# A change to a kernel

A Trainium2 kernel in raw Bass. Each change is traced through the code before it is run; then its result is given, and at the end why.

## The inputs

The reference program's inputs, by name, type and shape:

~~~text
x: float32 [128, 64, 128]
ctx_1024: float32 [128, 64, 128]
mask_1xS2_if1: int32 [1, 64]
L0_xattn_ln1_g: float32 [128]
L0_xattn_ln1_b: float32 [128]
L0_xattn_w_qkv: float32 [384, 128]
L0_xattn_w_prj1: float32 [128, 128]
L0_xattn_b_prj1: float32 [128]
L0_xattn_ln2_g: float32 [128]
L0_xattn_ln2_b: float32 [128]
L0_xattn_w_q: float32 [128, 128]
L0_xattn_w_kv: float32 [256, 128]
L0_xattn_w_prj2: float32 [128, 128]
L0_xattn_b_prj2: float32 [128]
L0_xattn_ln3_g: float32 [128]
L0_xattn_ln3_b: float32 [128]
L0_xattn_w_fc1: float32 [512, 128]
L0_xattn_b_fc1: float32 [512]
L0_xattn_w_fc2: float32 [128, 512]
L0_xattn_b_fc2: float32 [128]
L1_xattn_norm_w: float32 [128]
L1_xattn_Wq: float32 [128, 128]
L1_xattn_Wkv: float32 [256, 128]
L1_xattn_Wo: float32 [128, 128]
L2_xattn_Wqkv: float32 [128, 384]
L2_xattn_Wo1: float32 [128, 128]
L2_xattn_bo1: float32 [128]
L2_xattn_g1: float32 [128]
L2_xattn_b1: float32 [128]
L2_xattn_Wq: float32 [128, 128]
L2_xattn_Wk: float32 [128, 128]
L2_xattn_Wv: float32 [128, 128]
L2_xattn_Wo2: float32 [128, 128]
L2_xattn_bo2: float32 [128]
L2_xattn_g2: float32 [128]
L2_xattn_b2: float32 [128]
L2_xattn_W1: float32 [128, 512]
L2_xattn_bf1: float32 [512]
L2_xattn_W2: float32 [512, 128]
L2_xattn_bf2: float32 [128]
L2_xattn_g3: float32 [128]
L2_xattn_b3: float32 [128]
L3_xattn_Wqkv: float32 [128, 384]
L3_xattn_bqkv: float32 [384]
L3_xattn_Wos: float32 [128, 128]
L3_xattn_bos: float32 [128]
L3_xattn_Wq: float32 [128, 128]
L3_xattn_bq: float32 [128]
L3_xattn_Wkv: float32 [128, 256]
L3_xattn_bkv: float32 [256]
L3_xattn_Woc: float32 [128, 128]
L3_xattn_boc: float32 [128]
L3_xattn_W1: float32 [128, 512]
L3_xattn_b1: float32 [512]
L3_xattn_W2: float32 [512, 128]
L3_xattn_b2: float32 [128]
~~~

## The kernel

This version passes the check below. Parts that the changes do not touch are left out, as marked.

~~~python
from contextlib import ExitStack
import numpy as np
import concourse.bass as bass
from concourse import mybir
F32 = mybir.dt.float32
BF16 = mybir.dt.bfloat16
I32 = mybir.dt.int32
ALU = mybir.AluOpType
ACT = mybir.ActivationFunctionType
AX_X = mybir.AxisListType.X
P = 128
SEQS, LEN, DIM = 128, 64, 128
HEADS, HD = 16, 8
HID = 512
PAIRS = SEQS * LEN // P
STREAMS = 8
ROUNDS = PAIRS // STREAMS
LAYERS = 7
PER_ROUND = LAYERS * STREAMS
QUADS, SLOTS = 4, 4
HALVES = 2
HCH = HID // P
PRE = 2
UP, DOWN = 3, 5
SCALE = float(HD) ** -0.5
MASKED = -1e30
L0_SELF, L0_CROSS, L1_CROSS, L2_SELF, L2_CROSS, L3_SELF, L3_CROSS = range(LAYERS)
CROSS = {L0_CROSS, L1_CROSS, L2_CROSS, L3_CROSS}
PRE_NORM = {L0_SELF: 1e-5, L0_CROSS: 1e-5, L1_CROSS: 1e-6, L3_SELF: 1e-6, L3_CROSS: 1e-6}
POST_NORM = {L2_SELF: (0, 1e-5), L2_CROSS: (1, 1e-5)}
MLP = {L0_CROSS: 0, L2_CROSS: 1, L3_CROSS: 2}
MLP_PRE_NORM = {L0_CROSS: 1e-5, L3_CROSS: 1e-6}
MLP_POST_NORM = {L2_CROSS: (2, 1e-6)}
GELU = {L0_CROSS: ACT.Gelu, L2_CROSS: ACT.Gelu, L3_CROSS: ACT.Gelu_apprx_tanh}
Q_BIAS = {L0_SELF, L0_CROSS, L3_SELF, L3_CROSS}
K_BIAS = {L0_SELF, L3_SELF, L3_CROSS}
MASK = {L0_SELF: 0, L2_SELF: 1, L2_CROSS: 2}
ROW_SCALE = {L2_SELF: 0, L2_CROSS: 1}
def layer_of(j):
    return (j % PER_ROUND) // STREAMS
class Norm:
    def __init__(self, sb, name, steps, root):
        self.stats = sb(f"{name}_stats", [P, 2, 6])
        self.mean_var = sb(f"{name}_mean_var", [P, 2, 2])
        self.mean_sq = sb(f"{name}_mean_sq", [P, 2])
        self.var_eps = sb(f"{name}_var_eps", [P, 2])
        self.rstd = sb(f"{name}_rstd", [P, 2])
        self.normed = sb(f"{name}_normed", [P, 2, DIM])
        self.steps, self.root = steps, root
class Signal:
    def __init__(self, sem, per_layer):
        self.sem = sem
        self.per_layer = [per_layer.get(layer, 0) if isinstance(per_layer, dict) else per_layer
                          for layer in range(LAYERS)]
        self.round = STREAMS * sum(self.per_layer)
    def at(self, r, j, m=None):
        full, rest = divmod(j, PER_ROUND)
        before = full * self.round + sum(self.per_layer[layer_of(i)] for i in range(rest))
        return r * self.round + (before + (self.per_layer[layer_of(j)] if m is None else m))
def build(nc, a, out):
    ctx = ExitStack()
    with ctx:
        def sb(name, shape, dt=F32):
            return ctx.enter_context(nc.sbuf_tensor(name, shape, dt))
        def sem(name):
            return ctx.enter_context(nc.semaphore(name))
        def signal(name, per_layer=1):
            return Signal(sem(name), per_layer)
# ... lines 69 to 81 left out
        w_2 = sb("w_2", [P, len(MLP), HCH, DIM])
        b_q = sb("b_q", [P, LAYERS])
        b_k = sb("b_k", [P, LAYERS])
        b_v = sb("b_v", [P, LAYERS])
# ... lines 86 to 92 left out
        mask_bias = sb("mask_bias", [P, 3, LEN], BF16)
        row_scale = sb("row_scale", [P, 2])
        raw = sb("raw", [P, 20, DIM])
        raw_t = sb("raw_t", [P, 8, DIM])
        vecs = sb("vecs", [P, 8])
        b_v_wide = sb("b_v_wide", [P, 3, P])
        valid = sb("valid", [P, LEN])
        x_in = sb("x_in", [P, STREAMS, DIM])
        ctx_in = sb("ctx_in", [P, STREAMS, DIM])
        x = sb("x", [P, STREAMS, DIM])
        x_bias = sb("x_bias", [P, STREAMS, DIM])
        ctx_t = sb("ctx_t", [P, STREAMS, 2, 2, LEN])
        q_quads = sb("q_quads", [P, STREAMS, QUADS, P])
        k_slots = sb("k_slots", [P, STREAMS, SLOTS, P])
        v_ones = sb("v_ones", [P, STREAMS, 2, HEADS // 2, 32])
        row_max = sb("row_max", [P, HALVES, 8])
        scaled_max = sb("scaled_max", [P, HALVES, 8])
        shifted = sb("shifted", [P, HALVES, 512])
        probs = sb("probs", [P, HALVES, 4, P])
        pv_sb = sb("pv_sb", [P, HALVES, P])
        recip = sb("recip", [P, HEADS])
        attn = sb("attn", [P, DIM])
        attn_t = sb("attn_t", [P, P])
        minus_half = sb("minus_half", [P, 1])
        h_t = sb("h_t", [P, 2, 2, LEN])
# ... lines 118 to 122 left out
        def bank(name):
            return ctx.enter_context(nc.psum_tensor(name, [P, 512], F32))
# ... lines 125 to 130 left out
        ps_hidden = [bank("ps_hidden"), ps_q]
        first_in = sem("first_in")
        first_in_pool = sem("first_in_pool")
        consts_in_pool = sem("consts_in_pool")
        consts_in = sem("consts_in")
        setup_mem = sem("setup_mem")
        setup_pe = sem("setup_pe")
        setup_dve = sem("setup_dve")
        first = {L0_SELF: 1}
        x_loaded = [signal(f"x_loaded{s}") for s in range(STREAMS)]
        ctx_loaded = [signal(f"ctx_loaded{s}") for s in range(STREAMS)]
        stored = [signal(f"stored{s}") for s in range(STREAMS)]
        scores_ready = signal("scores_ready", HALVES)
        scores_t_ready = signal("scores_t_ready", HALVES)
        pv_ready = signal("pv_ready")
        pv_t_ready = signal("pv_t_ready")
        attn_t_ready = signal("attn_t_ready")
        y_ready = signal("y_ready")
        mlp_t_ready = signal("mlp_t_ready", {n: 1 for n in MLP})
        hidden_ready = signal("hidden_ready", {n: 1 for n in MLP})
        mlp_y_ready = signal("mlp_y_ready", {n: 1 for n in MLP})
        h_t_ready = signal("h_t_ready")
        ctx_t_ready = signal("ctx_t_ready", first)
        q_ready = signal("q_ready")
        k_ready = signal("k_ready")
        v_ready = signal("v_ready")
        max_done = signal("max_done", {n: 4 if n in ROW_SCALE else 2 for n in range(LAYERS)})
        shifted_ready = signal("shifted_ready", HALVES)
        recip_done = signal("recip_done")
        attn_ready = signal("attn_ready")
# ... lines 161 to 164 left out
        mlp_post_steps = signal("mlp_post_steps", {n: 3 for n in MLP_POST_NORM})
        pre_steps = signal("pre_steps", {n: 3 if n == L1_CROSS else 2 for n in PRE_NORM})
        rope_steps = signal("rope_steps", {L1_CROSS: 4})
        rope_ready = signal("rope_ready", {L1_CROSS: 1})
        k_slots_ready = signal("k_slots_ready")
        probs_ready = signal("probs_ready", HALVES)
        pv_copied = signal("pv_copied")
        attn_t_copied = signal("attn_t_copied")
        mlp_t_copied = signal("mlp_t_copied", {n: 1 for n in MLP})
        gelu_ready = signal("gelu_ready", {n: 1 for n in MLP})
        h_t_copied = signal("h_t_copied")
        ctx_t_copied = signal("ctx_t_copied", first)
        q_quads_ready = signal("q_quads_ready")
        v_ready_sb = signal("v_ready_sb")
        post_rstd = signal("post_rstd", {n: 4 for n in POST_NORM})
        mlp_rstd = signal("mlp_rstd", {n: 2 for n in MLP_PRE_NORM})
        mlp_post_rstd = signal("mlp_post_rstd", {n: 4 for n in MLP_POST_NORM})
        post_x_ready = signal("post_x_ready", {n: 1 for n in POST_NORM})
        mlp_post_x_ready = signal("mlp_post_x_ready", {n: 1 for n in MLP_POST_NORM})
        h_ready = signal("h_ready", {n: 1 for n in PRE_NORM})
        mlp_h_ready = signal("mlp_h_ready", {n: 1 for n in MLP_PRE_NORM})
        pre_rstd = signal("pre_rstd", {n: 1 if n == L1_CROSS else 2 for n in PRE_NORM})
        pre_norm = Norm(sb, "pre", pre_steps, pre_rstd)
        mlp_norm = Norm(sb, "mlp", mlp_steps, mlp_rstd)
        post_norm = Norm(sb, "post", post_steps, post_rstd)
# ... lines 190 to 195 left out
        def rounds(eng, phase):
            for j in range(-PRE - 1, STREAMS - 1):
                phase(0, j)
            with eng.Fori(0, ROUNDS - 1) as r:
                for j in range(STREAMS - 1, STREAMS - 1 + PER_ROUND):
                    phase(r, j)
            for j in range(STREAMS - 1, PER_ROUND + STREAMS - 1):
                phase(ROUNDS - 1, j)
        def exists(r, j):
            return not isinstance(r, int) or 0 <= PER_ROUND * r + j < PER_ROUND * ROUNDS
        def latest(r, j):
            return min(j, PER_ROUND * (ROUNDS - r) - 1) if isinstance(r, int) else j
        def has_mlp(r, j):
            return exists(r, j) and layer_of(j) in MLP
        def pre_source(j):
            return (x_in if layer_of(j) == L0_SELF else x)[:, j % STREAMS, :]
        def load_count(r, j):
            return r * 16 + (16 * (j // PER_ROUND) + 16)
        def first_round(r, j):
            return isinstance(r, int) and PER_ROUND * r + j < STREAMS
        def residual_read(r, j):
            if layer_of(j) in POST_NORM:
                return post_steps.sem, post_steps.at(r, j, 1)
            return x_ready.sem, x_ready.at(r, j)
        def mlp_residual_read(r, j):
            if layer_of(j) in MLP_POST_NORM:
                return mlp_post_steps.sem, mlp_post_steps.at(r, j, 1)
            return mlp_x_ready.sem, mlp_x_ready.at(r, j)
        def last_x_signal(layer):
            if layer in MLP:
                return mlp_post_x_ready if layer in MLP_POST_NORM else mlp_x_ready
            return attention_x_signal(layer)
        def attention_x_signal(layer):
            return post_x_ready if layer in POST_NORM else x_ready
        def col(name, lo=0):
            return a[name][lo:lo + P].unsqueeze(1)
        def row(name):
            return a[name].unsqueeze(0).to_broadcast([P, DIM])
        def chunks(name, n):
            return a[name].rearrange("(n p) c -> p n c", p=P) if n > 1 else a[name]
# ... lines 236 to 248 left out
        N_FIRST = len(loads)
        loads += [
# ... lines 251 to 261 left out
            (w_2[:, 1, :, :], chunks("L2_xattn_W2", 4)), (w_2[:, 2, :, :], chunks("L3_xattn_W2", 4)),
            (b_q[:, 5:6], col("L3_xattn_bqkv")), (b_k[:, 5:6], col("L3_xattn_bqkv", 128)),
            (b_v[:, 5:6], col("L3_xattn_bqkv", 256)), (b_q[:, 6:7], col("L3_xattn_bq")),
            (b_k[:, 6:7], col("L3_xattn_bkv")), (b_v[:, 6:7], col("L3_xattn_bkv", 128)),
            (b_o_rows[:, 0, :], row("L0_xattn_b_prj1")), (b_o_rows[:, 1, :], row("L0_xattn_b_prj2")),
# ... lines 267 to 278 left out
        N_LOADS = len(loads)
        def load_constants(eng, which):
            for n in range(which, N_LOADS, 3):
                done = (first_in_pool if n < N_FIRST else consts_in_pool) if which == 2 else \
                       (first_in if n < N_FIRST else consts_in)
                eng.dma_start(*loads[n]).then_inc(done, 16)
        pool_first, pool_all = len(range(2, N_FIRST, 3)), len(range(2, N_LOADS, 3))
        def wait_first_loads(eng):
            eng.wait_ge(first_in, 16 * (N_FIRST - pool_first))
            eng.wait_ge(first_in_pool, 16 * pool_first)
        def wait_other_loads(eng):
            eng.wait_ge(consts_in, 16 * (N_LOADS - N_FIRST - (pool_all - pool_first)))
            eng.wait_ge(consts_in_pool, 16 * (pool_all - pool_first))
        scaled_to = [(w_q[:, 0, :], 0), (w_k[:, 0, :], 0), (w_v[:, 0, :], 0), (w_q[:, 1, :], 2)] + \
                    [(w_1[:, 0, c * P:(c + 1) * P], 4) for c in range(HCH)] + [(w_q[:, 2, :], 6)]
        copied_to = [w_o[:, 0, :], w_o[:, 1, :], w_k[:, 1, :], w_v[:, 1, :], w_k[:, 2, :], w_v[:, 2, :],
                     w_o[:, 2, :]] + [w_2[:, 0, c, :] for c in range(HCH)]
        setup_banks = [ps_scores[0], ps_scores[1], ps_scores_t, ps_post, ps_pre]
        def setup_psum(n):
            return setup_banks[n // 4][:, (n % 4) * P:(n % 4 + 1) * P]
        N_MEM = 8
        STORED_0 = 1
        with nc.Block() as block:
            @block.sync
            def _(sp):
                load_constants(sp, 0)
                def load(n, s):
                    sp.dma_start(x_in[:, s, :], x_dram[bass.ds(n, 1), :, :].rearrange("n p c -> (n p) c")
                                 if not isinstance(n, int) else x_dram[n]).then_inc(x_loaded[s].sem, 16)
                    sp.dma_start(ctx_in[:, s, :], ctx_dram[bass.ds(n, 1), :, :].rearrange("n p c -> (n p) c")
                                 if not isinstance(n, int) else ctx_dram[n]).then_inc(ctx_loaded[s].sem, 16)
                def store(r, n, s):
                    sp.wait_ge(mlp_x_ready.sem, mlp_x_ready.at(r, PER_ROUND - STREAMS + s))
                    sp.dma_start(out_dram[bass.ds(n, 1), :, :].rearrange("n p c -> (n p) c")
                                 if not isinstance(n, int) else out_dram[n], x[:, s, :]).then_inc(stored[s].sem, 16)
                for s in range(STREAMS):
                    load(s, s)
                with sp.Fori(0, ROUNDS - 1) as r:
                    pair = [sp.snap(STREAMS * r + k) for k in range(2 * STREAMS)]
                    sp.wait_ge(h_ready.sem, h_ready.at(r, STREAMS - 1))
                    sp.wait_ge(x_bias_ready.sem, x_bias_ready.at(r, STREAMS - 1))
                    sp.wait_ge(ctx_t_ready.sem, ctx_t_ready.at(r, STREAMS - 1))
                    for s in range(STREAMS):
                        load(pair[STREAMS + s], s)
                    for s in range(STREAMS):
                        store(r, pair[s], s)
                for s in range(STREAMS):
                    store(ROUNDS - 1, PAIRS - STREAMS + s, s)
                for s in range(STREAMS):
                    sp.wait_ge(stored[s].sem, 16 * ROUNDS + STORED_0)
            @block.gpsimd
            def _(pool):
                load_constants(pool, 2)
                pool.memset(v_ones[:, :, :, :, 0:16], 0.0).then_inc(setup_mem, 1)
                pool.memset(b_o_rows[:, L1_CROSS, :], 0.0).then_inc(setup_mem, 1)
                pool.memset(minus_half[:, :], -0.5).then_inc(setup_mem, 1)
                wait_other_loads(pool)
                pool.wait_ge(setup_dve, SETUP_DVE)
                def inverse_root(r, j, norm, m=None):
                    b = j % 2
                    pool.wait_ge(norm.steps.sem, norm.steps.at(r, j, m))
                    pool.tensor_tensor(norm.rstd[:, b:b + 1], norm.var_eps[:, b:b + 1], minus_half[:, :],
                                       ALU.pow).then_inc(norm.root.sem, 1)
                def normalised(r, j, norm, src, rms=False):
                    b = j % 2
                    if not rms:
                        pool.tensor_tensor(norm.normed[:, b, :], src, norm.mean_var[:, b, 0:1]
                                           .to_broadcast([P, DIM]), ALU.subtract).then_inc(norm.root.sem, 1)
                        src = norm.normed[:, b, :]
                    pool.wait_ge(norm.root.sem, norm.root.at(r, j, 1 if rms else 2))
                    return pool.tensor_tensor(norm.normed[:, b, :], src, norm.rstd[:, b:b + 1]
                                              .to_broadcast([P, DIM]), ALU.mult)
                def pre_norm_end(r, j):
                    layer = layer_of(j)
                    if layer in PRE_NORM:
                        inverse_root(r, j, pre_norm)
                        normalised(r, j, pre_norm, pre_source(j), rms=layer == L1_CROSS) \
                            .then_inc(h_ready.sem, 1)
                def mlp_norm_end(r, j):
                    if layer_of(j) in MLP_PRE_NORM:
                        inverse_root(r, j, mlp_norm)
                        normalised(r, j, mlp_norm, x[:, j % STREAMS, :]).then_inc(mlp_h_ready.sem, 1)
                def post_norm_end(r, j, norm, which, ready):
                    s, g, b = j % STREAMS, which[0], j % 2
                    inverse_root(r, j, norm, 3)
                    normalised(r, j, norm, x[:, s, :]).then_inc(norm.root.sem, 1)
                    pool.wait_ge(norm.root.sem, norm.root.at(r, j, 3))
                    pool.tensor_tensor(norm.normed[:, b, :], norm.normed[:, b, :], post_g[:, g, :],
                                       ALU.mult).then_inc(norm.root.sem, 1)
                    pool.wait_ge(norm.root.sem, norm.root.at(r, j, 4))
                    pool.tensor_tensor(x[:, s, :], norm.normed[:, b, :], post_b[:, g, :],
                                       ALU.add).then_inc(ready.sem, 1)
                def residual_end(r, j):
                    if layer_of(j) in POST_NORM:
                        post_norm_end(r, j, post_norm, POST_NORM[layer_of(j)], post_x_ready)
                def mlp_residual_end(r, j):
                    if layer_of(j) in MLP_POST_NORM:
                        post_norm_end(r, j, mlp_post_norm, MLP_POST_NORM[layer_of(j)], mlp_post_x_ready)
# ... lines 377 to 389 left out
                def mlp_bias(r, j):
                    layer, s = layer_of(j), j % STREAMS
                    done = attention_x_signal(layer)
                    pool.wait_ge(done.sem, done.at(r, j))
                    pool.tensor_tensor(x_bias[:, s, :], x[:, s, :], b_2_rows[:, MLP[layer], :],
                                       ALU.add).then_inc(mlp_x_bias_ready.sem, 1)
# ... lines 396 to 412 left out
            def _(act):
                load_constants(act, 1)
                wait_other_loads(act)
                act.wait_ge(setup_mem, N_MEM)
                act.wait_ge(setup_dve, SETUP_DVE)
                def copy_h_t(r, j):
                    act.wait_ge(h_t_ready.sem, h_t_ready.at(r, j))
                    nc.scalar.copy(h_t[:, :, :, :], ps_pre[:, P:2 * P].rearrange("p (b t) -> p b t", b=2)
                                   .unsqueeze(2).to_broadcast([P, 2, 2, LEN])).then_inc(h_t_copied.sem, 1)
                    if layer_of(j) == L0_SELF:
                        act.wait_ge(ctx_t_ready.sem, ctx_t_ready.at(r, j))
                        nc.scalar.copy(ctx_t[:, j % STREAMS, :, :, :], ps_pre[:, 0:P]
                                       .rearrange("p (b t) -> p b t", b=2).unsqueeze(2)
                                       .to_broadcast([P, 2, 2, LEN])).then_inc(ctx_t_copied.sem, 1)
                def copy_q(r, j):
                    layer, s = layer_of(j), j % STREAMS
                    if layer == L1_CROSS:
                        act.wait_ge(rope_ready.sem, rope_ready.at(r, j))
                        src = rope_qk[:, 0, :]
                    else:
                        act.wait_ge(q_ready.sem, q_ready.at(r, j))
                        src = ps_q[:, 0:P]
                    for g in range(QUADS):
                        rows = slice(32 * g, 32 * g + 32)
                        if layer in Q_BIAS:
                            ins = nc.scalar.activation(q_quads[rows, s, g, :], src[rows, :], ACT.Identity,
                                                       bias=b_q[rows, layer:layer + 1])
                        else:
                            ins = nc.scalar.copy(q_quads[rows, s, g, :], src[rows, :])
                    ins.then_inc(q_quads_ready.sem, 1)
                def copy_v(r, j):
                    s = j % STREAMS
                    act.wait_ge(v_ready.sem, v_ready.at(r, j))
                    for e in range(2):
                        rows = slice(64 * e, 64 * e + 64)
                        ins = nc.scalar.copy(
                            v_ones[rows, s, :, :, HD * e:HD * e + HD].rearrange("p b h d -> p (b h) d"),
                            ps_pre[rows, 256:512].rearrange("p (bh e d) -> p bh e d", e=2, d=HD)[:, :, e, :])
                    ins.then_inc(v_ready_sb.sem, 1)
                def copy_pv(r, j):
                    act.wait_ge(pv_ready.sem, pv_ready.at(r, j))
                    nc.scalar.copy(pv_sb[:, :, :], ps_post[:, 0:256].rearrange("p (u t) -> p u t", u=2)) \
                        .then_inc(pv_copied.sem, 1)
                def copy_attn_t(r, j):
                    act.wait_ge(attn_t_ready.sem, attn_t_ready.at(r, j))
                    nc.scalar.copy(attn_t[:, :], ps_post[:, 0:P]).then_inc(attn_t_copied.sem, 1)
                def copy_mlp_t(r, j):
                    act.wait_ge(mlp_t_ready.sem, mlp_t_ready.at(r, j))
                    nc.scalar.copy(mlp_h_t[:, :], ps_pre[:, 0:P]).then_inc(mlp_t_copied.sem, 1)
                def gelus(r, j):
                    layer = layer_of(j)
                    act.wait_ge(hidden_ready.sem, hidden_ready.at(r, j))
                    for c in range(HCH):
                        ins = nc.scalar.activation(gelu[:, j % 2, c, :], ps_hidden[j % 2][:, c * P:(c + 1) * P], GELU[layer],
                                                   bias=b_1[:, MLP[layer], c:c + 1])
                    ins.then_inc(gelu_ready.sem, 1)
                def exps(r, j, u):
                    act.wait_ge(scores_t_ready.sem, scores_t_ready.at(r, j, u + 1))
                    nc.scalar.activation(probs[:, u, :, :], ps_scores_t[:, :]
                                         .rearrange("p (h t) -> p h t", h=4), ACT.Exp,
                                         scale=SCALE).then_inc(probs_ready.sem, 1)
                def phase(r, j):
                    core, post, pre = exists(r, j), exists(r, j - 1), exists(r, j + PRE)
                    up, odd = has_mlp(r, j - UP), (j - UP) % 2 == 1
                    if post:
# ... lines 478 to 482 left out
                    if pre:
                        copy_h_t(r, j + PRE)
                    if core:
                        exps(r, j, 0)
                    if post:
                        copy_attn_t(r, j - 1)
                    if pre and layer_of(j + PRE) != L1_CROSS:
                        copy_q(r, j + PRE)
                    if pre:
# ... lines 492 to 500 left out
            def _(pe):
# ... lines 502 to 515 left out
                pe.wait_ge(setup_dve, SETUP_DVE)
                pe.wait_ge(setup_mem, N_MEM)
                def bank_pre_free(r, j):
                    if exists(r, j - 1):
                        pe.wait_ge(v_ready_sb.sem, v_ready_sb.at(r, j - 1))
                    if has_mlp(r, j - PRE - UP):
                        pe.wait_ge(mlp_t_copied.sem, mlp_t_copied.at(r, j - PRE - UP))
                def pre_h(r, j):
                    layer, s = layer_of(j), j % STREAMS
                    if layer in PRE_NORM:
                        pe.wait_ge(h_ready.sem, h_ready.at(r, j))
                        src = pre_norm.normed[:, j % 2, :]
                    else:
                        done = last_x_signal(layer_of(j - STREAMS))
                        pe.wait_ge(done.sem, done.at(r, j - STREAMS))
                        src = x[:, s, :]
                    bank_pre_free(r, j)
                    nc.tensor.transpose(ps_pre[:, P:2 * P], src, ident[:, :]).then_inc(h_t_ready.sem, 1)
                    if layer == L0_SELF:
                        pe.wait_ge(ctx_loaded[s].sem, load_count(r, j))
                        pe.wait_ge(h_t_copied.sem, h_t_copied.at(r, j))
                        nc.tensor.transpose(ps_pre[:, 0:P], ctx_in[:, s, :], ident[:, :]) \
                            .then_inc(ctx_t_ready.sem, 1)
                def pre_qk(r, j):
                    layer, s = layer_of(j), j % STREAMS
                    pe.wait_ge(h_t_copied.sem, h_t_copied.at(r, j))
                    tokens = h_t[:, :, 0, :]
                    kv_tokens = ctx_t[:, s, :, 0, :] if layer in CROSS else tokens
                    if (j - PRE - 1 - UP) % 2 == 1 and has_mlp(r, j - PRE - 1 - UP):
                        pe.wait_ge(gelu_ready.sem, gelu_ready.at(r, j - PRE - 1 - UP))
                    ins = nc.tensor.matmul(ps_q[:, 0:P], w_q[:, layer, :], tokens, start=True, stop=True)
                    if layer == L1_CROSS:
                        ins = nc.tensor.matmul(ps_q[:, P:2 * P], w_q_rot[:, :], tokens, start=True, stop=True)
                    ins.then_inc(q_ready.sem, 1)
                    if has_mlp(r, j - PRE - DOWN):
                        pe.wait_ge(*mlp_residual_read(r, j - PRE - DOWN))
                    ins = nc.tensor.matmul(ps_k[:, 0:P], w_k[:, layer, :], kv_tokens, start=True, stop=True)
                    if layer == L1_CROSS:
                        ins = nc.tensor.matmul(ps_k[:, P:2 * P], w_k_rot[:, :], kv_tokens, start=True, stop=True)
                    ins.then_inc(k_ready.sem, 1)
                def pre_v(r, j):
                    layer, s = layer_of(j), j % STREAMS
                    if layer == L0_SELF:
                        pe.wait_ge(ctx_t_copied.sem, ctx_t_copied.at(r, j))
                    for b in range(2):
                        src = ctx_t[:, s, b, :, :] if layer in CROSS else h_t[:, b, :, :]
                        ins = nc.tensor.matmul(ps_pre[:, 256 + b * P:256 + (b + 1) * P],
                                               src.rearrange("p k t -> p (k t)"), w_v[:, layer, :],
                                               start=True, stop=True)
                    ins.then_inc(v_ready.sem, 1)
                def scores(r, j, u):
                    layer, s = layer_of(j), j % STREAMS
                    if u == 0:
                        pe.wait_ge(q_quads_ready.sem, q_quads_ready.at(r, j))
                        pe.wait_ge(k_slots_ready.sem, k_slots_ready.at(r, j))
                    for g in (2 * u, 2 * u + 1):
                        cols = slice((g % 2) * 256, (g % 2) * 256 + 256)
                        for b in range(2):
                            ins = nc.tensor.matmul(ps_scores[u][64 * b:64 * b + 64, cols],
                                                   q_quads[:, s, g, 64 * b:64 * b + 64],
                                                   k_slots[:, s, :, 64 * b:64 * b + 64],
                                                   start=True, stop=layer not in MASK)
                        if layer in MASK:
                            for b in range(2):
                                ins = nc.tensor.matmul(ps_scores[u][64 * b:64 * b + 64, cols],
                                                       ident_bf[:, 64 * b:64 * b + 64],
                                                       mask_bias[:, MASK[layer], :].unsqueeze(1)
                                                       .to_broadcast([P, SLOTS, LEN]),
                                                       start=False, stop=True)
                    ins.then_inc(scores_ready.sem, 1)
                def transposes(r, j, u):
                    pe.wait_ge(shifted_ready.sem, shifted_ready.at(r, j, u + 1))
                    if u:
                        pe.wait_ge(probs_ready.sem, probs_ready.at(r, j, u))
                    for h in range(4):
                        ins = nc.tensor.transpose(ps_scores_t[:, h * P:(h + 1) * P],
                                                  shifted[:, u, h * P:(h + 1) * P], ident[:, :])
                    ins.then_inc(scores_t_ready.sem, 1)
                def values(r, j, u):
                    s = j % STREAMS
                    if u == 0:
                        pe.wait_ge(v_ready_sb.sem, v_ready_sb.at(r, j))
# ... lines 598 to 600 left out
                    for b in range(2):
                        for h in range(4):
                            ins = nc.tensor.matmul(ps_post[32 * h:32 * h + 32, u * P + 64 * b:u * P + 64 * b + 64],
                                                   v_ones[:, s, b, 4 * u + h, :],
                                                   probs[:, u, h, 64 * b:64 * b + 64], start=True, stop=True)
                    if u == HALVES - 1:
                        ins.then_inc(pv_ready.sem, 1)
                def pv_t(r, j):
                    pe.wait_ge(pv_copied.sem, pv_copied.at(r, j))
                    for u in range(HALVES):
                        ins = nc.tensor.transpose(ps_post[:, 256 + u * P:256 + (u + 1) * P], pv_sb[:, u, :],
                                                  ident[:, :])
                    ins.then_inc(pv_t_ready.sem, 1)
                def attn_turn(r, j):
                    pe.wait_ge(attn_ready.sem, attn_ready.at(r, j))
                    nc.tensor.transpose(ps_post[:, 0:P], attn[:, :], ident[:, :]) \
                        .then_inc(attn_t_ready.sem, 1)
                def project(r, j):
                    pe.wait_ge(attn_t_copied.sem, attn_t_copied.at(r, j))
                    nc.tensor.matmul(ps_post[:, P:2 * P], attn_t[:, :], w_o[:, layer_of(j), :],
                                     start=True, stop=True).then_inc(y_ready.sem, 1)
                def mlp_turn(r, j):
                    layer, s = layer_of(j), j % STREAMS
                    if layer in MLP_PRE_NORM:
                        pe.wait_ge(mlp_h_ready.sem, mlp_h_ready.at(r, j))
                        src = mlp_norm.normed[:, j % 2, :]
                    else:
                        done = attention_x_signal(layer)
                        pe.wait_ge(done.sem, done.at(r, j))
                        src = x[:, s, :]
                    last_v = latest(r, j + UP + PRE - 1)
                    pe.wait_ge(v_ready_sb.sem, v_ready_sb.at(r, last_v))
                    nc.tensor.transpose(ps_pre[:, 0:P], src, ident[:, :]).then_inc(mlp_t_ready.sem, 1)
                def mlp_up(r, j):
                    pe.wait_ge(mlp_t_copied.sem, mlp_t_copied.at(r, j))
                    if j % 2 == 1:
                        last_q = latest(r, j + UP + PRE)
                        q_read = rope_ready if layer_of(last_q) == L1_CROSS else q_quads_ready
                        pe.wait_ge(q_read.sem, q_read.at(r, last_q))
                    for c in range(HCH):
                        ins = nc.tensor.matmul(ps_hidden[j % 2][:, c * P:(c + 1) * P],
                                               w_1[:, MLP[layer_of(j)], c * P:(c + 1) * P], mlp_h_t[:, :],
                                               start=True, stop=True)
                    ins.then_inc(hidden_ready.sem, 1)
                def mlp_down(r, j):
                    pe.wait_ge(gelu_ready.sem, gelu_ready.at(r, j))
                    last_k = latest(r, j + DOWN + PRE - 1)
                    pe.wait_ge(k_slots_ready.sem, k_slots_ready.at(r, last_k))
                    if not exists(r, j + DOWN + PRE - 1) and has_mlp(r, j - 1):
                        pe.wait_ge(*mlp_residual_read(r, j - 1))
                    for c in range(HCH):
                        ins = nc.tensor.matmul(ps_k[:, 256:384], gelu[:, j % 2, c, :], w_2[:, MLP[layer_of(j)], c, :],
                                               start=c == 0, stop=c == HCH - 1)
                    ins.then_inc(mlp_y_ready.sem, 1)
                def phase(r, j):
                    core, post, pre = exists(r, j), exists(r, j - 1), exists(r, j + PRE)
                    up, down, odd = has_mlp(r, j - UP), has_mlp(r, j - DOWN), (j - UP) % 2 == 1
                    if core:
                        scores(r, j, 0)
                    if post:
                        values(r, j - 1, 0)
                        values(r, j - 1, 1)
                    if core:
                        scores(r, j, 1)
                    if up:
                        mlp_turn(r, j - UP)
                    if post:
                        pv_t(r, j - 1)
                    if core:
                        transposes(r, j, 0)
                    if down:
                        mlp_down(r, j - DOWN)
                    if pre:
                        pre_h(r, j + PRE)
                    if up and not odd:
                        mlp_up(r, j - UP)
                    if post:
                        attn_turn(r, j - 1)
                    if pre:
                        pre_qk(r, j + PRE)
                        pre_v(r, j + PRE)
                    if post:
                        project(r, j - 1)
                    if core:
                        transposes(r, j, 1)
                    if up and odd:
                        mlp_up(r, j - UP)
                rounds(pe, phase)
            @block.vector
            def _(dve):
                v = nc.vector
                v.memset(q_quads[:, :, :, :], 0.0).then_inc(setup_mem, 1)
                for rows, one, zero in ((slice(0, 64), 16, 24), (slice(64, 128), 24, 16)):
                    v.memset(v_ones[rows, :, :, :, one:one + HD], 1.0).then_inc(setup_mem, 1)
                    v.memset(v_ones[rows, :, :, :, zero:zero + HD], 0.0).then_inc(setup_mem, 1)
                wait_first_loads(dve)
                for s in range(STREAMS):
                    v.memset(x[:, s, 0:1], 0.0).then_inc(stored[s].sem, STORED_0)
                done = [0]
                def step(ins):
                    done[0] += 1
                    ins.then_inc(setup_dve, 1)
                def settle():
                    dve.wait_ge(setup_dve, done[0])
                dve.wait_ge(setup_pe, 1)
                for n in range(8):
                    step(v.tensor_copy(raw_t[:, n, :], setup_psum(n)))
# ... lines 708 to 710 left out
                for n, dst in enumerate(copied_to):
                    step(v.tensor_copy(dst, setup_psum(len(scaled_to) + n)))
                dve.wait_ge(setup_pe, 2)
                wait_other_loads(dve)
                dve.wait_ge(setup_mem, N_MEM)
                step(v.tensor_copy(b_q[:, 0:1], ps_q[:, 0:1]))
                step(v.tensor_copy(b_k[:, 0:1], ps_q[:, 1:2]))
                step(v.tensor_copy(b_v[:, 0:1], ps_q[:, 2:3]))
                step(v.tensor_copy(b_q[:, 1:2], ps_q[:, 3:4]))
                step(v.tensor_tensor(b_1[:, 0, :], ps_q[:, 4:8], b_1[:, 0, :], ALU.add))
                settle()
# ... lines 722 to 724 left out
                for w, w_rot in ((w_q, w_q_rot), (w_k, w_k_rot)):
                    src = w[:, L1_CROSS, :].rearrange("p (h a d) -> p h a d", a=2, d=HD // 2)
                    dst = w_rot[:, :].rearrange("p (h a d) -> p h a d", a=2, d=HD // 2)
                    step(v.tensor_scalar(dst[:, :, 0, :], src[:, :, 1, :], -1.0, None, ALU.mult))
# ... lines 729 to 741 left out
                for i, src in enumerate((valid, mask_f)):
                    step(v.tensor_scalar(mask_bias[:, 1 + i, :], src[:, :], row_scale[:, i:i + 1], None,
                                         ALU.mult))
                dve.wait_ge(setup_pe, 3)
                for i, layer in enumerate((0, 5, 6)):
                    step(v.tensor_tensor(b_o_rows[:, layer, :], ps_k[:, i * P:(i + 1) * P],
# ... lines 748 to 750 left out
                def norm_begin(r, j, norm, src, eps, at=0, rms=False):
# ... lines 752 to 754 left out
                    v.bn_aggr(norm.mean_var[:, b, :], norm.stats[:, b, :]).then_inc(norm.steps.sem, 1)
                    dve.wait_ge(norm.steps.sem, norm.steps.at(r, j, at + 1))
                    var = norm.mean_var[:, b, 1:2]
                    if rms:
                        v.scalar_tensor_tensor(out=norm.mean_sq[:, b:b + 1], in0=norm.mean_var[:, b, 0:1],
                                               scalar=norm.mean_var[:, b, 0:1], in1=var,
                                               op0=ALU.mult, op1=ALU.add).then_inc(norm.steps.sem, 1)
                        dve.wait_ge(norm.steps.sem, norm.steps.at(r, j, at + 2))
                        var = norm.mean_sq[:, b:b + 1]
                    v.tensor_scalar(norm.var_eps[:, b:b + 1], var, eps, None, ALU.add) \
                        .then_inc(norm.steps.sem, 1)
                def post_norm_begin(r, j, norm, which):
                    dve.wait_ge(norm.steps.sem, norm.steps.at(r, j, 1))
                    norm_begin(r, j, norm, x[:, j % STREAMS, :], which[1], at=1)
                def pre_norm_begin(r, j):
                    layer, s = layer_of(j), j % STREAMS
                    if layer not in PRE_NORM:
                        return
                    if layer == L0_SELF:
                        dve.wait_ge(x_loaded[s].sem, load_count(r, j))
                    else:
                        before = last_x_signal(layer_of(j - STREAMS))
                        dve.wait_ge(before.sem, before.at(r, j - STREAMS))
                    norm_begin(r, j, pre_norm, pre_source(j), PRE_NORM[layer], rms=layer == L1_CROSS)
                def mlp_norm_begin(r, j):
                    if layer_of(j) in MLP_PRE_NORM:
                        dve.wait_ge(x_ready.sem, x_ready.at(r, j))
                        norm_begin(r, j, mlp_norm, x[:, j % STREAMS, :], MLP_PRE_NORM[layer_of(j)])
                def pre_k(r, j):
                    layer, s = layer_of(j), j % STREAMS
                    mask = slot_mask[:, :].unsqueeze(2).to_broadcast([P, SLOTS, P])
                    dve.wait_ge(k_ready.sem, k_ready.at(r, j))
                    src = ps_k[:, 0:P]
                    if layer == L1_CROSS:
                        dve.wait_ge(q_ready.sem, q_ready.at(r, j))
                        cos = rope_cos[:, :].unsqueeze(1).to_broadcast([P, 2, LEN])
                        sin = rope_sin[:, :].unsqueeze(1).to_broadcast([P, 2, LEN])
                        def two(t):
                            return t.rearrange("p (b t) -> p b t", b=2)
                        for i, ps in enumerate((ps_q, ps_k)):
                            v.tensor_tensor(two(rope_a[:, i, :]), two(ps[:, 0:P]), cos,
                                            ALU.mult).then_inc(rope_steps.sem, 1)
                            v.tensor_tensor(two(rope_b[:, i, :]), two(ps[:, P:2 * P]), sin,
                                            ALU.mult).then_inc(rope_steps.sem, 1)
                        dve.wait_ge(rope_steps.sem, rope_steps.at(r, j))
                        v.tensor_tensor(rope_qk[:, :, :], rope_a[:, :, :], rope_b[:, :, :],
                                        ALU.add).then_inc(rope_ready.sem, 1)
                        dve.wait_ge(rope_ready.sem, rope_ready.at(r, j))
                        src = rope_qk[:, 1, :]
                    src = src.unsqueeze(1).to_broadcast([P, SLOTS, P])
                    if layer in K_BIAS:
                        ins = v.scalar_tensor_tensor(out=k_slots[:, s, :, :], in0=src,
                                                     scalar=b_k[:, layer:layer + 1], in1=mask,
                                                     op0=ALU.add, op1=ALU.mult)
                    else:
                        ins = v.tensor_tensor(k_slots[:, s, :, :], src, mask, ALU.mult)
                    ins.then_inc(k_slots_ready.sem, 1)
                def shift(r, j, u):
                    layer = layer_of(j)
                    per_half = 2 if layer in ROW_SCALE else 1
                    heads = ps_scores[u][:, :].rearrange("p (h k) -> p h k", k=LEN)
                    dst = shifted[:, u, :].rearrange("p (h k) -> p h k", k=LEN)
                    dve.wait_ge(scores_ready.sem, scores_ready.at(r, j, u + 1))
                    v.tensor_reduce(row_max[:, u, :], heads, AX_X, ALU.max).then_inc(max_done.sem, 1)
                    dve.wait_ge(max_done.sem, max_done.at(r, j, per_half * u + 1))
                    if layer in ROW_SCALE:
                        scale = row_scale[:, ROW_SCALE[layer]:ROW_SCALE[layer] + 1]
                        v.tensor_scalar(scaled_max[:, u, :], row_max[:, u, :], scale, None,
                                        ALU.mult).then_inc(max_done.sem, 1)
                        dve.wait_ge(max_done.sem, max_done.at(r, j, per_half * u + 2))
                        ins = v.scalar_tensor_tensor(
                            out=dst, in0=heads, scalar=scale,
                            in1=scaled_max[:, u, :].unsqueeze(2).to_broadcast([P, 8, LEN]),
                            op0=ALU.mult, op1=ALU.subtract)
                    else:
                        ins = v.tensor_tensor(dst, heads, row_max[:, u, :].unsqueeze(2)
                                              .to_broadcast([P, 8, LEN]), ALU.subtract)
                    ins.then_inc(shifted_ready.sem, 1)
                def normalise(r, j):
                    dve.wait_ge(pv_t_ready.sem, pv_t_ready.at(r, j))
                    view = ps_post[:, 256:512].rearrange("p (h w e d) -> p h w e d", w=2, e=2, d=HD)
                    v.reciprocal(recip[:, :].rearrange("p (h e) -> p h e", e=2),
                                 view[:, :, 1, :, 0]).then_inc(recip_done.sem, 1)
                    dve.wait_ge(recip_done.sem, recip_done.at(r, j))
                    v.tensor_tensor(attn[:, :].rearrange("p (h e d) -> p h e d", e=2, d=HD), view[:, :, 0, :, :],
                                    recip[:, :].rearrange("p (h e) -> p h e", e=2).unsqueeze(3)
                                    .to_broadcast([P, HEADS // 2, 2, HD]), ALU.mult).then_inc(attn_ready.sem, 1)
                def residual(r, j):
                    layer, s = layer_of(j), j % STREAMS
                    dve.wait_ge(y_ready.sem, y_ready.at(r, j))
                    dve.wait_ge(x_bias_ready.sem, x_bias_ready.at(r, j))
                    if layer == L0_SELF:
                        dve.wait_ge(stored[s].sem, r * 16 + 16 * (j // PER_ROUND) + STORED_0)
                    after = post_steps if layer in POST_NORM else x_ready
                    v.tensor_tensor(x[:, s, :], ps_post[:, P:2 * P], x_bias[:, s, :],
                                    ALU.add).then_inc(after.sem, 1)
                    if layer in POST_NORM:
                        post_norm_begin(r, j, post_norm, POST_NORM[layer])
                def mlp_residual(r, j):
                    layer, s = layer_of(j), j % STREAMS
                    dve.wait_ge(mlp_y_ready.sem, mlp_y_ready.at(r, j))
                    dve.wait_ge(mlp_x_bias_ready.sem, mlp_x_bias_ready.at(r, j))
                    after = mlp_post_steps if layer in MLP_POST_NORM else mlp_x_ready
                    v.tensor_tensor(x[:, s, :], ps_k[:, 256:384], x_bias[:, s, :],
                                    ALU.add).then_inc(after.sem, 1)
                    if layer in MLP_POST_NORM:
                        post_norm_begin(r, j, mlp_post_norm, MLP_POST_NORM[layer])
                def phase(r, j):
                    core, post, pre = exists(r, j), exists(r, j - 1), exists(r, j + PRE)
                    down = has_mlp(r, j - DOWN)
                    if core:
                        shift(r, j, 0)
                    if post:
# ... lines 868 to 881 left out
SETUP_RAW_T = 8
SETUP_WIDE = SETUP_RAW_T + 9 + 11 + 5 + 3
SETUP_DVE = SETUP_WIDE + 4 + 4 + 6 + 3
def constants():
    c = np.arange(P)
    half = HD // 2
    inv_freq = (np.float32(1.0) / np.float32(10000.0) ** (np.arange(half, dtype=np.float32) / np.float32(half))).astype(np.float32)
    angle = (np.arange(LEN, dtype=np.float32)[None, :] * inv_freq[(c % half)][:, None]).astype(np.float32)
    return {
        "c_ident": np.eye(P, dtype=np.float32),
        "c_slot": ((c[:, None] // HD) % SLOTS == np.arange(SLOTS)[None, :]).astype(np.float32),
        "c_causal": ((c[:, None] % LEN) >= np.arange(LEN)[None, :]).astype(np.float32),
        "c_cos": np.cos(angle).astype(np.float32),
        "c_sin": np.sin(angle).astype(np.float32),
    }
def kernel(**inputs):
# ... lines 898 to 901 left out
    for name, value in {**inputs, **constants()}.items():
        value = np.ascontiguousarray(value)
        arrays[f"in_{name}"] = value
        aps[name] = nc.dram_tensor(f"in_{name}", value.shape, mybir.dt.from_np(value.dtype),
                                   kind="ExternalInput").ap()
    out = nc.dram_tensor("out_0", (SEQS, LEN, DIM), F32, kind="ExternalOutput").ap()
# ... lines 908 to 911 left out
~~~

## The check

Each version is built for the chip and then run in the instruction-level simulator with its race detector on. The run must end, and the outputs must be finite and agree with the reference within bounds. A version can fail by a data race, a semaphore race, a deadlock, NaN or inf, wrong values, a read of memory that it has not written, or a refusal by the build. The simulator fills memory that was never written with NaN and refuses most reads of bytes that still belong to an earlier tile.

## Change 1, to the kernel above

~~~diff
--- before.py
+++ after.py
@@ -102,7 +102,7 @@
         x = sb("x", [P, STREAMS, DIM])
         x_bias = sb("x_bias", [P, STREAMS, DIM])
         ctx_t = sb("ctx_t", [P, STREAMS, 2, 2, LEN])
-        q_quads = sb("q_quads", [P, STREAMS, QUADS, P])
+        q_rows = sb("q_rows", [P, STREAMS, P])
         k_slots = sb("k_slots", [P, STREAMS, SLOTS, P])
         v_ones = sb("v_ones", [P, STREAMS, 2, HEADS // 2, 32])
         row_max = sb("row_max", [P, HALVES, 8])
@@ -140,7 +140,7 @@
         x_loaded = [signal(f"x_loaded{s}") for s in range(STREAMS)]
         ctx_loaded = [signal(f"ctx_loaded{s}") for s in range(STREAMS)]
         stored = [signal(f"stored{s}") for s in range(STREAMS)]
-        scores_ready = signal("scores_ready", HALVES)
+        scores_ready = signal("scores_ready")
         scores_t_ready = signal("scores_t_ready", HALVES)
         pv_ready = signal("pv_ready")
         pv_t_ready = signal("pv_t_ready")
@@ -174,7 +174,7 @@
         gelu_ready = signal("gelu_ready", {n: 1 for n in MLP})
         h_t_copied = signal("h_t_copied")
         ctx_t_copied = signal("ctx_t_copied", first)
-        q_quads_ready = signal("q_quads_ready")
+        q_rows_ready = signal("q_rows_ready")
         v_ready_sb = signal("v_ready_sb")
         post_rstd = signal("post_rstd", {n: 4 for n in POST_NORM})
         mlp_rstd = signal("mlp_rstd", {n: 2 for n in MLP_PRE_NORM})
@@ -296,7 +296,7 @@
         setup_banks = [ps_scores[0], ps_scores[1], ps_scores_t, ps_post, ps_pre]
         def setup_psum(n):
             return setup_banks[n // 4][:, (n % 4) * P:(n % 4 + 1) * P]
-        N_MEM = 8
+        N_MEM = 7
         STORED_0 = 1
         with nc.Block() as block:
             @block.sync
@@ -432,14 +432,12 @@
                     else:
                         act.wait_ge(q_ready.sem, q_ready.at(r, j))
                         src = ps_q[:, 0:P]
-                    for g in range(QUADS):
-                        rows = slice(32 * g, 32 * g + 32)
-                        if layer in Q_BIAS:
-                            ins = nc.scalar.activation(q_quads[rows, s, g, :], src[rows, :], ACT.Identity,
-                                                       bias=b_q[rows, layer:layer + 1])
-                        else:
-                            ins = nc.scalar.copy(q_quads[rows, s, g, :], src[rows, :])
-                    ins.then_inc(q_quads_ready.sem, 1)
+                    if layer in Q_BIAS:
+                        ins = nc.scalar.activation(q_rows[:, s, :], src, ACT.Identity,
+                                                   bias=b_q[:, layer:layer + 1])
+                    else:
+                        ins = nc.scalar.copy(q_rows[:, s, :], src)
+                    ins.then_inc(q_rows_ready.sem, 1)
                 def copy_v(r, j):
                     s = j % STREAMS
                     act.wait_ge(v_ready.sem, v_ready.at(r, j))
@@ -563,26 +561,29 @@
                                                src.rearrange("p k t -> p (k t)"), w_v[:, layer, :],
                                                start=True, stop=True)
                     ins.then_inc(v_ready.sem, 1)
-                def scores(r, j, u):
-                    layer, s = layer_of(j), j % STREAMS
-                    if u == 0:
-                        pe.wait_ge(q_quads_ready.sem, q_quads_ready.at(r, j))
+                def scores(r, j, w):
+                    layer, s = layer_of(j), j % STREAMS
+                    if w == 0:
+                        pe.wait_ge(q_rows_ready.sem, q_rows_ready.at(r, j))
                         pe.wait_ge(k_slots_ready.sem, k_slots_ready.at(r, j))
-                    for g in (2 * u, 2 * u + 1):
-                        cols = slice((g % 2) * 256, (g % 2) * 256 + 256)
+                    cols = slice(w * 256, w * 256 + 256)
+                    for u in range(HALVES):
+                        rows = slice(32 * (2 * u + w), 32 * (2 * u + w) + 32)
                         for b in range(2):
                             ins = nc.tensor.matmul(ps_scores[u][64 * b:64 * b + 64, cols],
-                                                   q_quads[:, s, g, 64 * b:64 * b + 64],
-                                                   k_slots[:, s, :, 64 * b:64 * b + 64],
+                                                   q_rows[rows, s, 64 * b:64 * b + 64],
+                                                   k_slots[rows, s, :, 64 * b:64 * b + 64],
                                                    start=True, stop=layer not in MASK)
-                        if layer in MASK:
+                    if layer in MASK:
+                        for u in range(HALVES):
                             for b in range(2):
                                 ins = nc.tensor.matmul(ps_scores[u][64 * b:64 * b + 64, cols],
                                                        ident_bf[:, 64 * b:64 * b + 64],
                                                        mask_bias[:, MASK[layer], :].unsqueeze(1)
                                                        .to_broadcast([P, SLOTS, LEN]),
                                                        start=False, stop=True)
-                    ins.then_inc(scores_ready.sem, 1)
+                    if w == 1:
+                        ins.then_inc(scores_ready.sem, 1)
                 def transposes(r, j, u):
                     pe.wait_ge(shifted_ready.sem, shifted_ready.at(r, j, u + 1))
                     if u:
@@ -635,7 +636,7 @@
                     pe.wait_ge(mlp_t_copied.sem, mlp_t_copied.at(r, j))
                     if j % 2 == 1:
                         last_q = latest(r, j + UP + PRE)
-                        q_read = rope_ready if layer_of(last_q) == L1_CROSS else q_quads_ready
+                        q_read = rope_ready if layer_of(last_q) == L1_CROSS else q_rows_ready
                         pe.wait_ge(q_read.sem, q_read.at(r, last_q))
                     for c in range(HCH):
                         ins = nc.tensor.matmul(ps_hidden[j % 2][:, c * P:(c + 1) * P],
@@ -666,14 +667,14 @@
                         mlp_turn(r, j - UP)
                     if post:
                         pv_t(r, j - 1)
-                    if core:
-                        transposes(r, j, 0)
                     if down:
                         mlp_down(r, j - DOWN)
                     if pre:
                         pre_h(r, j + PRE)
                     if up and not odd:
                         mlp_up(r, j - UP)
+                    if core:
+                        transposes(r, j, 0)
                     if post:
                         attn_turn(r, j - 1)
                     if pre:
@@ -689,7 +690,6 @@
             @block.vector
             def _(dve):
                 v = nc.vector
-                v.memset(q_quads[:, :, :, :], 0.0).then_inc(setup_mem, 1)
                 for rows, one, zero in ((slice(0, 64), 16, 24), (slice(64, 128), 24, 16)):
                     v.memset(v_ones[rows, :, :, :, one:one + HD], 1.0).then_inc(setup_mem, 1)
                     v.memset(v_ones[rows, :, :, :, zero:zero + HD], 0.0).then_inc(setup_mem, 1)
@@ -814,7 +814,7 @@
                     per_half = 2 if layer in ROW_SCALE else 1
                     heads = ps_scores[u][:, :].rearrange("p (h k) -> p h k", k=LEN)
                     dst = shifted[:, u, :].rearrange("p (h k) -> p h k", k=LEN)
-                    dve.wait_ge(scores_ready.sem, scores_ready.at(r, j, u + 1))
+                    dve.wait_ge(scores_ready.sem, scores_ready.at(r, j))
                     v.tensor_reduce(row_max[:, u, :], heads, AX_X, ALU.max).then_inc(max_done.sem, 1)
                     dve.wait_ge(max_done.sem, max_done.at(r, j, per_half * u + 1))
                     if layer in ROW_SCALE:
~~~

### Trace

1. The diff, hunk by hunk.
- `q_quads [P, 8, 4, P]` becomes `q_rows [P, 8, P]`.
- `scores_ready` goes from 2 to 1 per job; `q_quads_ready` is renamed `q_rows_ready`, still 1 per job.
- `N_MEM` goes from 8 to 7.
- `copy_q`: one ScalarE instruction over 128 partitions instead of four over 32.
- `scores`: its third argument is now column half `w`. Each call writes `ps_scores[0]` and `ps_scores[1]`, with 32-partition operands. One increment comes at `w == 1`.
- `mlp_up`: the renamed semaphore.
- PE `phase`: `transposes(r, j, 0)` moves behind `mlp_down`, `pre_h` and the even `mlp_up`.
- DVE: the `q_quads` memset goes, and `shift` waits for `scores_ready.at(r, j)`.

2. Setup count. Pool memsets give 3. DVE gave 1 for `q_quads` plus 2 x 2 for `v_ones`, so 5. That made 8; now it is 3 + 4 = 7. The waits on `N_MEM` can be met and still require every printed increment.

3. Do the bytes read from `q_rows` exist? `copy_q` writes `q_rows[:, s, :]` on all partitions and columns, from `ps_q[:, 0:P]` or `rope_qk[:, 0, :]`, with bias `b_q[:, layer:layer + 1]`. The `scores` matmuls read only `q_rows[rows, s, 64b:64b+64]`, after `q_rows_ready`. No zero fill is needed, because the other rows are no longer contracted.

4. Is the arithmetic equal? Old group g had q zero outside rows 32g to 32g+31, bank g // 2 and columns (g % 2) * 256. With g = 2u + w, the new rows are 32(2u + w), the bank is u and the columns are w * 256. Four cases: (u,w) = (0,0) rows 0, (0,1) rows 32, (1,0) rows 64, (1,1) rows 96. The dropped products were exact zeros. `k_slots` has the slot mask within each 32 rows, so each slot still picks one head. Values agree.

5. Operand legality. Both operands start at the same partition, 0, 32, 64 or 96; the outputs start at 0 or 64 with 64 rows, and N = 4 x 64 = 256. The Trainium skill's TensorE page permits row positions at 0/32/64/96 and takes the column position from the output start. Each matmul stays within one 2 KiB bank.

6. Do different row tiles write one bank together? The skill's PSUM page says two TensorE writes from different row tiles into one bank and quadrant collide. Within one call, row tile 0 goes to bank 0 and row tile 64 to bank 1 (`w = 0`), or 32 to bank 0 and 96 to bank 1 (`w = 1`). The two `b` matmuls of one bank share a row tile. Between the calls, bank 0 goes from row tile 0 to row tile 32. For j >= 1, `values(r, j - 1, 0)` and `values(r, j - 1, 1)` stand between; they contract over all 128 rows and so use every row group and, through h = 0..3, every column group. For job 0 there are no `values`, but its layer is L0_SELF, which is in `MASK`: full-row mask matmuls for b = 0 and 1 stand between. The last job, 447, has `post` true. In Fori rounds both `core` and `post` are true, so the separator is always there.

7. Mask matmul after a small tile: bank 0's mask uses all rows, including row tile 0 that wrote bank 0, so it cannot run beside that writer in the same cells. The same holds for bank 1 and row 64.

8. Accumulation bits. At `w = 0`, start sets columns 0:256, then the mask adds with `start=False`. At `w = 1`, start clears the bank's bits in those quadrants, but the first group is already finished and its data stays. In the mask branch both u are in different banks, and b uses different quadrants. No open group is cleared.

9. Can `scores(r, j, 0)` overwrite bank 1 while DVE reads it? Previously bank 1 was written only by the second call. In phase j-1 the PE runs `transposes(r, j - 1, 1)`, which waits for `shifted_ready.at(r, j - 1, 2)`, the end of the last read of bank 1. For job 7 that value is 14. The wait is on the PE queue before the new write. Bank 0 is covered by the same wait.

10. DVE reads. `scores_ready.at(r, j)` is j + 1 in the prologue: job 0 needs 1, job 7 needs 8; one round adds 56. The increment sits on the final `w = 1` matmul, and PE matmuls complete in order, so both banks are complete. Rewriting `shifted[:, 0]` is safe: its reader `transposes(j - 1, 0)` precedes these scores. `shifted[:, 1]` likewise.

11. Does the later `scores_ready` close a cycle? `shift(j, 0)` now needs `values(j - 1, *)`. Those need probabilities of j-1, whose shifts DVE did in phase j-1, and `v_ready_sb`. Lines 598 to 600 are left out, so any further wait there is not judged. The printed DVE `phase` heads name `post = exists(r, j - 1)` and `down = has_mlp(r, j - DOWN)` but not job j-2, so nothing printed makes job j-2 wait behind `shift(j, 0)`.

12. Moved `transposes(j, 0)`: does something before it wait for ScalarE work behind `exps(j, 0)`? `pre_h(j + 2)` needs `mlp_t_copied(j - 3)`. ScalarE's `copy_h_t(j + 2)` is printed before `exps(j, 0)` and itself needs `pre_h`; hence `copy_mlp_t(j - 3)` must already precede `copy_h_t`, otherwise the passing version would stop. Even `mlp_up(j - 3)` needs that same copy. For L0_SELF the second transpose needs `h_t_copied(j + 2)`, also before `exps(j, 0)`. `mlp_down(j - 5)` needs gelu of an earlier phase and `k_slots_ready(j + 1)`, whose `q_ready`/`k_ready` come from phase j-1. No cycle appears.

13. Did the moved wait guard other buffers? `mlp_down` writes `ps_k[:, 256:384]`: `k_slots_ready` covers K's reader, and `pre_qk(j + 1)` waited for the residual of j-6. `pre_h` has `bank_pre_free`. Even `mlp_up(j - 3)` reuses `ps_hidden[0]` after `mlp_down(j - 5)` waited for its gelu. `ps_scores_t` is free because `values(j - 1, 1)` needs `exps(j - 1, 1)`; the wait line is among the omitted lines, but the order against `values` is unchanged.

14. `ps_q` reuse: odd `mlp_up` waits for `q_rows_ready` of `latest(j + 5)`, or `rope_ready`. The next `pre_qk` waits for `h_t_copied`, which ScalarE issues behind the previous `copy_q`; ScalarE is strict FIFO. `q_rows` slot j % 8 was last read by `scores(j - 8)`, long before `q_ready(j)` on the PE queue.

15. Weighing. No fault follows from the printed lines. The riskiest new access is two row tiles writing `ps_scores[0]` for different `w`; the full-row `values` calls, or `if layer in MASK` at job 0, separate them. The forecast is a pass, with leftover doubt about the builder's handling of 32-row by 64-column tiles and the omitted waits.

Verdict before the run: it passes the check (chance of passing: 86 in 100).

### Result

The version failed with a data race.

~~~text
PsumBankConflict: PSUM bank conflict (core 0): PE WRITE(ps_scores0) and the earlier PE WRITE(ps_scores0) both use PSUM bank 0, partitions 0-31, and nothing orders them: the earlier instruction is PE instruction #44 and engine PE is only synchronized with PE instructions through #39. PSUM collision: two Tensor Engine matmuls from different row tiles (stationary operands at SBUF partitions 0 and 32, tiling mode 32x64) write the same PSUM bank quadrant (partitions 0-63 and 0-63) without ordering. The PE array runs different row tiles of one tiling mode concurrently; on trn2 this is NRT error 1004 (PSUM_COLLISION) at 4 or more fp32 columns per matmul and silently wrong sums at 1-2 columns.
Prior Instruction I-4706 :  PE Matmult wait:S[k_slots_ready]>=1 out=[dt.float32@ps_scores0_set:[[512, 64], [1, 256]]] in=[dt.float32@k_slots_set:[[4096, 32], [128, 4], [1, 64]], dt.float32@q_rows_set:[[1024, 32], [1, 64]]] start_tensor_calc=True stop_tensor_calc=False tile_size=(32, 64) tile_position=(0, 0) 
Current Instruction I-4714 :  PE Matmult out=[dt.float32@ps_scores0_set+256:[[512, 64], [1, 256]]] in=[dt.float32@k_slots_set+131072:[[4096, 32], [128, 4], [1, 64]], dt.float32@q_rows_set+32768:[[1024, 32], [1, 64]]] start_tensor_calc=True stop_tensor_calc=False tile_size=(32, 64) tile_position=(32, 0) 
~~~

## Trying a fix

The message names two PE writes to ps_scores0, partitions 0-31: I-4706 with operands at partition 0 (w = 0, u = 0, b = 0) and I-4714 at partition 32 (w = 1). Four score and four mask matmuls per masked call give exactly that distance of eight. Change 1's 32-row slices created the row tiles. Step 6 saw the pair but took full-row matmuls between the calls as ordering; PE is synchronized only through #39, before #44. Later jobs share the slip: the printed waits in values concern older work. Bank 1 has it with rows 64 and 96. A repair can make the w = 1 call wait for completion of w = 0. An increment on each call's last matmul and one wait cover both banks and both b; the DVE wait then means two increments per job.

~~~diff
--- before.py
+++ after.py
@@ -141,5 +141,5 @@
         ctx_loaded = [signal(f"ctx_loaded{s}") for s in range(STREAMS)]
         stored = [signal(f"stored{s}") for s in range(STREAMS)]
-        scores_ready = signal("scores_ready")
+        scores_ready = signal("scores_ready", HALVES)
         scores_t_ready = signal("scores_t_ready", HALVES)
         pv_ready = signal("pv_ready")
@@ -567,4 +567,6 @@
                         pe.wait_ge(q_rows_ready.sem, q_rows_ready.at(r, j))
                         pe.wait_ge(k_slots_ready.sem, k_slots_ready.at(r, j))
+                    else:
+                        pe.wait_ge(scores_ready.sem, scores_ready.at(r, j, 1))
                     cols = slice(w * 256, w * 256 + 256)
                     for u in range(HALVES):
@@ -583,6 +585,5 @@
                                                        .to_broadcast([P, SLOTS, LEN]),
                                                        start=False, stop=True)
-                    if w == 1:
-                        ins.then_inc(scores_ready.sem, 1)
+                    ins.then_inc(scores_ready.sem, 1)
                 def transposes(r, j, u):
                     pe.wait_ge(shifted_ready.sem, shifted_ready.at(r, j, u + 1))
~~~

Before w = 1, PE waits for 112r + 2j + 1, supplied by its own w = 0 call, so no cycle arises. In-order matmul completion makes that cover both banks. DVE waits for 112r + 2j + 2, both calls complete. The next job's w = 0 follows the shifted_ready waits, which order it behind this job. The remaining risk is a fault hidden so far, in the mask matmuls behind small tiles or the moved transposes; I-4710 to I-4713 raised no report. Chance of passing: 88 in 100.

The patched version passed the check.

The run confirms that a wait for the `w = 0` call clears the conflict in both banks; the patched version was not run on a chip. The patch cures the reported fault. It gives up the change's single `scores_ready` increment per job and any overlap across the two `scores` calls, the mask matmuls of `w = 0` included. The 32-row operands, single `copy_q` instruction and moved `transposes(r, j, 0)` stay. The conflict in bank 1 and those of later jobs were read from the code and never reported singly. For later jobs that reading also rests on lines 598 to 600, in `values`, which are left out and may hold a further wait.

## Why change 1 failed

The Trainium skill's PSUM page gives the rule: different row tiles of one tiling mode must not write one bank and quadrant at the same time, and software has to order them. Matmuls complete in program order and an engine-attached increment fires on completion, so a PE wait on such an increment supplies that order.

The passing kernel contracted all 128 partitions, with zeros in `q_quads`, so it had no row tiles there. Between jobs, the `shifted_ready` waits already order the banks.

On a chip, adjacent writes of this kind give error 1004. Here mask or `values` matmuls over 128 rows stand between, and whether they keep the tiles apart is not run and not stated, so harm is unclear.

The trace in hindsight. Step 6 cited the right rule and then closed the case because "full-row mask matmuls for b = 0 and 1 stand between". The rule asks for synchronization, and that had to be looked for as a wait.

The printed code would have shown the gap: both `pe.wait_ge` lines in `scores` sit under `if w == 0`, and job 0 has `post` false, so not one wait lies between the two calls. Step 15 repeated the closure while naming the access as the riskiest.

Step 7 argues in the same way from occupied cells. Its conclusion fits the runs, since the patched version passed with the mask matmuls still directly behind the small tiles, but a pass does not prove its reason. The counts of steps 2 and 10 hold for the version traced.

To carry over. When matmuls are cut to operands of 32 or 64 rows, list for each PSUM bank and quadrant the successive row tiles of one tiling mode that write it. Between differing ones, require a semaphore wait that covers the earlier write, directly or through another engine, or an explicit drain. Other matmuls in between do not count as that wait or drain for this check.
